# A change to a kernel

A Trainium2 kernel in raw Bass for eight cores. Each change is traced through the code before it is run; then its result is given, and at the end why.

## The inputs

From the reference program:

~~~python
kernel_name = 'mk_adaln_d1_jaxref_1024_23f766'
def setup_inputs(seed: int = 0):
    np.random.seed(seed)
    _w = jnp.asarray
    def _L0_attn_setup():
        import jax, jax.numpy as jnp
        import numpy as np
        DIM = 1024
        B, T = (4, 8192)
        key = jax.random.key(seed)
        ks = jax.random.split(key, 5)
        scale = 1.0 / np.sqrt(DIM)
        x = jax.random.normal(ks[0], (B, T, DIM), dtype=jnp.float32)
        w_in = jax.random.uniform(ks[1], (DIM, DIM), jnp.float32, -scale, scale)
        b_in = jax.random.uniform(ks[2], (DIM,), jnp.float32, -scale, scale)
        a = jnp.zeros((DIM,), jnp.float32)
        b = jnp.ones((DIM,), jnp.float32)
        w_out = jax.random.uniform(ks[3], (DIM, DIM), jnp.float32, -scale, scale)
        b_out = jax.random.uniform(ks[4], (DIM,), jnp.float32, -scale, scale)
        return {'x': x, 'w_in': w_in, 'b_in': b_in, 'a': a, 'b': b, 'w_out': w_out, 'b_out': b_out}
    _L0_attn_in = _L0_attn_setup()
    def _L0_ffn_setup():
        import jax, jax.numpy as jnp
        import numpy as np
        D_MODEL = 1024
        key = jax.random.key(seed)
        k_x, k_w, k_a1, k_a2 = jax.random.split(key, 4)
        x = jax.random.normal(k_x, (4, 2048, D_MODEL), dtype=jnp.float32)
        weight = jax.random.normal(k_w, (D_MODEL, D_MODEL), dtype=jnp.float32) * 0.02
        aux_weight1 = jax.random.normal(k_a1, (D_MODEL, D_MODEL), dtype=jnp.float32) * 0.02
        aux_weight2 = jax.random.normal(k_a2, (D_MODEL, D_MODEL), dtype=jnp.float32) * 0.02
        bias = jnp.zeros((D_MODEL,), dtype=jnp.float32)
        return {'x': x, 'weight': weight, 'aux_weight1': aux_weight1, 'aux_weight2': aux_weight2, 'bias': bias}
    _L0_ffn_in = _L0_ffn_setup()
    _L0_c = _w((lambda *s: np.random.randn(*s).astype(np.float32) * 0.05)(16, 1024))
    _L0_wmod = _w((lambda *s: np.random.randn(*s).astype(np.float32) * 0.05)(1024, 6 * 1024) * (1024 ** -0.5))
    _d = {
        "L0_attn_x": _L0_attn_in["x"],
        "L0_attn_w_in": _L0_attn_in["w_in"],
        "L0_attn_b_in": _L0_attn_in["b_in"],
        "L0_attn_a": _L0_attn_in["a"],
        "L0_attn_b": _L0_attn_in["b"],
        "L0_attn_w_out": _L0_attn_in["w_out"],
        "L0_attn_b_out": _L0_attn_in["b_out"],
        "L0_ffn_weight": _L0_ffn_in["weight"],
        "L0_ffn_aux_weight1": _L0_ffn_in["aux_weight1"],
        "L0_ffn_aux_weight2": _L0_ffn_in["aux_weight2"],
        "L0_ffn_bias": _L0_ffn_in["bias"],
        "L0_c": _L0_c,
        "L0_wmod": _L0_wmod,
    }
    _x0 = _d["L0_attn_x"]
    _d["L0_attn_x"] = jax.random.normal(jax.random.fold_in(jax.random.key(seed), 1), (16, 4096, 1024), dtype=_x0.dtype)
    del _x0
    return _d
~~~

## The kernel

This version passes the check below. Parts that the changes do not touch are left out, as marked.

~~~python
import contextlib
import numpy as np
import concourse.bass as bass
import concourse.mybir as mybir
from concourse.bass_utils import run_bass_kernel_spmd
F32 = mybir.dt.float32
BF16 = mybir.dt.bfloat16
AF = mybir.ActivationFunctionType
ALU = mybir.AluOpType
D = 1024
NCH = 8
SEQ = [(1, 0), (2, 0)]
for _k in range(1, NCH):
    SEQ += [(1, _k), (3, _k - 1), (2, _k)]
SEQ += [(3, NCH - 1)]
NG = len(SEQ)
LATE = (0, NG - 2)
# ... lines 18 to 23 left out
W_QUAD = [0, 2, 3, 1, 0]
O_QUAD = [0, 2, 1, 3]
# ... lines 26 to 28 left out
RES_Q = [3, 1, 2, 0]
APPLY_Q = [0, 1, 3, 2]
G3_PLACE = [1, 3, 0, 2]
def ln_early(n):
    t, k = SEQ[n]
    if t == 1 and k >= 1:
        return 2 * k
    return 1 if n == 1 else None
def ln_ahead(n):
    t, k = SEQ[n]
    return 2 * k + 3 if t == 3 and k + 2 < NCH else None
MOD_AFTER = {4: 0, 5: 1, 6: 2, 7: 3, 8: 4, 9: 5, 10: 6, 12: 7, 13: 8, 14: 9, 15: 10}
MOD_G1 = {(0, 1): 11, (0, 3): 12, (1, 1): 13, (1, 3): 14}
# ... lines 42 to 51 stand in the diff
    return 12 * n + 4 * i + m + 1
EV22, EV12, EV11 = 0, 1, 2
CP1, CP2, CP5 = 0, 1, 2
def build_program():
    nc = bass.Bass("TRN2", target_bir_lowering=False)
    x_h = nc.dram_tensor("x", [NCH, 4, 128, 4, 512], F32, kind="ExternalInput").ap()
    a1_h = nc.dram_tensor("a1t", [4, 128, 4, 512], F32, kind="ExternalInput").ap()
    a2_h = nc.dram_tensor("a2", [4, 128, 4, 512], F32, kind="ExternalInput").ap()
    wt_h = nc.dram_tensor("wt", [4, 128, 4, 512], F32, kind="ExternalInput").ap()
    win_h = nc.dram_tensor("wint", [4, 128, 4, 512], F32, kind="ExternalInput").ap()
    wout_h = nc.dram_tensor("woutt", [4, 128, 4, 512], F32, kind="ExternalInput").ap()
    wmod_h = nc.dram_tensor("wmod", [48, 128, 8, 128], F32, kind="ExternalInput").ap()
    c_h = nc.dram_tensor("ct", [128, 8, 32], F32, kind="ExternalInput").ap()
    sel_h = nc.dram_tensor("sel", [128, 2], F32, kind="ExternalInput").ap()
# ... lines 66 to 72 stand in the diff
        def sb(name, shape, dt=F32):
            return stp.enter_context(nc.sbuf_tensor(name, shape, dt))
        def sem(name):
            return stp.enter_context(nc.semaphore(name))
        XA = sb("XA", [128, 4, 4, 512])
        YB = sb("YB", [128, 4, 4, 512])
        XC = sb("XC", [128, 4, 4, 512])
# ... lines 80 to 82 left out
        XR = sb("XR", [128, 4, 512])
# ... lines 84 to 92 left out
        MOD = sb("MOD", [128, 48, 2])
# ... lines 94 to 101 left out
        W = [stp.enter_context(nc.psum_tensor(f"w{i}", [128, 512], F32)) for i in range(4)]
# ... lines 103 to 126 left out
        s_modv = sem("s_modv")
# ... lines 128 to 131 left out
        s_lo = sem("s_lo")
        s_cp = sem("s_cp")
        s_ev = sem("s_ev")
# ... lines 135 to 142 stand in the diff
        s_stat = sem("s_stat")
        s_row = sem("s_row")
        s_b1 = sem("s_b1")
# ... lines 146 to 168 left out
        def res_scale(n, i, m):
            t, k = SEQ[n]
            ct = [4 + m, m, 4 + m, m][i]
            b = [1, 1, 0, 0][i]
            if t == 1:
                return vecs[:, 1, ct:ct + 1], bb[:, ct:ct + 1]
            if t == 2:
                return MOD[:, 16 + ct, b:b + 1], GAB[:, ct, b:b + 1]
            return 1.0, vecs[:, 4, ct:ct + 1]
        def md_bank(g):
            if g < 11:
# ... lines 180 to 185 stand in the diff
                    sy.wait_ge(s_wlo, j - 2)
                src = (a1_h if j < 5 else wt_h)[W_QUAD[j % 5]]
                sy.dma_start(out=SV[:, j % 3], in_=src).then_inc(s_rw[j % 3], 16)
            def prep_out(w, e):
                z = 7 * w + e
                sy.wait_ge(s_plo, z + 1)
                sy.dma_start(out=ws_d[w, PREP_O[e]].rearrange("p h k c -> p (h k c)"),
                             in_=OST[z % 2].rearrange("p a c -> p (a c)")
                             ).then_inc(s_po[z % 2], 16)
            def weight_load(q):
# ... lines 196 to 199 left out
                if q < 3:
                    sy.wait_ge(s_mm, 4 * (13 + q) + 4)
                else:
                    sy.wait_ge(s_mm, mm_cnt((q - 3) // 7, (q - 3) % 7, 3))
                if o == 0 and SEQ[n][1] == 0:
                    zl = 7 * g + 6
# ... lines 206 to 234 stand in the diff
            raw_load(0)
            sy.dma_start(out=YB[:, 0], in_=a2_h[0]).then_inc(s_yq[0], 16)
            raw_load(1)
            sy.dma_start(out=YB[:, 2], in_=a2_h[2]).then_inc(s_yq[2], 16)
            raw_load(2)
            sy.dma_start(out=YB[:, 1], in_=a2_h[1]).then_inc(s_yq[1], 16)
            sy.dma_start(out=YB[:, 3], in_=a2_h[3]).then_inc(s_yq[3], 16)
            raw_load(3)
            for q in (0, 3, 2, 1):
                sy.dma_start(out=XA[:, q], in_=win_h[q]).then_inc(s_xq[q], 16)
            raw_load(4)
            for i, q in ((0, 0), (1, 2), (2, 1)):
                sy.wait_ge(s_olo, i + 1)
                sy.dma_start(out=YB[:, q], in_=wout_h[q]).then_inc(s_yq[q], 16)
# ... lines 249 to 253 left out
            sy.wait_ge(s_olo, 4)
            sy.dma_start(out=YB[:, 3], in_=wout_h[3]).then_inc(s_yq[3], 16)
# ... lines 256 to 260 left out
            sy.wait_ge(s_plo, 7)
            for q in RES_Q:
                sy.dma_start(out=XA[:, q], in_=x_h[0, q]).then_inc(s_xq[q], 16)
# ... lines 264 to 270 left out
            for n, (t, k) in enumerate(SEQ):
                pt = SEQ[n - 1][0] if n else 0
                for o in range(7):
                    weight_load(7 * n + o + 3)
                    if n == 0 and o < 4:
                        prep_out(2, 2 * o)
# ... lines 277 to 300 stand in the diff
                    gp.wait_ge(s_md, u // 2)
                gp.dma_start(out=WU[u % 2], in_=wmod_h[u]).then_inc(s_mu[u % 2], 16)
            def bounce(l):
                gp.wait_ge(s_row, l + 1)
                gp.dma_start(out=st_d[l % 2], in_=SS[:, 0, 0, :]).then_inc(s_b1, 16)
                gp.wait_ge(s_b1, 16 * (l + 1))
                gp.dma_start(out=NR[:],
                             in_=st_d[l % 2].rearrange("(j r) (p i) -> r p j i", r=32, i=4)[0]
                             ).then_inc(s_b2, 16)
                gp.wait_ge(s_rs, l + 1)
                gp.dma_start(out=mr_d[l % 2].rearrange("j (p i) -> p j i", i=4),
                             in_=NR[:]).then_inc(s_b3, 16)
                gp.wait_ge(s_b3, 16 * (l + 1))
# ... lines 314 to 326 stand in the diff
                for kk in range(4):
                    te.matmul(ps[:], WR[:, wslot, 0, kk, c], OR[:, oslot, 0, kk, :],
                              start=(first and kk == 0), stop=False, skip_group_check=True)
# ... lines 330 to 386 left out
            for n, (t, k) in enumerate(SEQ):
                le = ln_early(n)
                la = ln_ahead(n)
                for o in range(7):
# ... lines 391 to 393 left out
                    for m in range(4):
                        if o == 0:
                            if n == 0:
                                te.wait_ge(s_gev, 24 + m + 1)
                            else:
                                te.wait_ge(s_c21, 4 * (n - 1) + m + 1)
# ... lines 400 to 403 left out
                        elif o == 1:
                            te.wait_ge(s_cp, ev_cnt(n, CP1, m))
                        elif o == 2:
                            if n == 0:
                                te.wait_ge(s_gev, 28 + m + 1)
                            else:
                                te.wait_ge(s_ev, ev_cnt(n - 1, EV11, m))
# ... lines 411 to 414 left out
                            if m == 3 and le is not None:
                                te.wait_ge(s_row, le + 1)
                            if m == 3 and n == NG - 1:
                                te.wait_ge(s_row, LN_LAST + 1)
                        elif o == 3:
                            te.wait_ge(s_cp, ev_cnt(n, CP2, m))
                        elif o == 4:
                            te.wait_ge(s_cp, ev_cnt(n, CP5, m))
                        elif o == 5:
                            te.wait_ge(s_ev, ev_cnt(n, EV22, m))
                        else:
                            te.wait_ge(s_ev, ev_cnt(n, EV12, m))
                            if m == 3 and la is not None:
                                te.wait_ge(s_row, la + 1)
# ... lines 429 to 432 left out
                            mod_step(MOD_G1[o, m])
                        if n == 1 and (o, m) in MOD_G2:
                            te.wait_ge(s_ev, ev_cnt(0, EV11, 3))
# ... lines 436 to 442 stand in the diff
                            te.wait_ge(s_ev, ev_cnt(n, EV12, 3))
                            stats(la, W[3])
                    if n == 1 and o == 1:
                        te.wait_ge(s_mdr, 24)
                        stats(1, W[3])
                if n == 0:
                    te.wait_ge(s_c21, 4)
                    for g in MOD_GAP:
                        mod_step(g)
                if t == 2 and n in LATE:
                    te.wait_ge(s_ev, ev_cnt(n, EV11, 3))
                    stats(LN_LAST, W[3])
        def vector_program(ve):
# ... lines 456 to 465 left out
            def o_lo(i):
                src = (YB if i < 4 else XC)[:, O_QUAD[i % 4]]
# ... lines 468 to 470 left out
            def prep_lo(w, e):
                z = 7 * w + e
                R = (XA, YB, YB)[w]
                ve.wait_ge(s_phi, z + 1)
                if e == 1:
                    ve.scalar_tensor_tensor(prep_dst(z, 1),
                                            R[:, PREP_Q[e]], -1.0, prep_dst(z, 0),
                                            ALU.mult, ALU.subtract).then_inc(s_plo, 1)
                else:
                    ve.tensor_tensor(prep_dst(z, 1), R[:, PREP_Q[e]], prep_dst(z, 0),
                                     ALU.subtract).then_inc(s_plo, 1)
            def prep_s(w, i):
                R = (XA, YB, YB)[w]
                if i == 0:
# ... lines 485 to 488 left out
                    ve.tensor_tensor(R[:, 3], R[:, 1], R[:, 3], ALU.add).then_inc(s_pc, 1)
# ... lines 490 to 496 left out
            def lo(n, o):
                q = 7 * n + o
                ve.wait_ge(s_hi, q + 1)
                ve.tensor_tensor(OR[:, q % 3, 1], t_src(n, o), OR[:, q % 3, 0],
                                 ALU.subtract).then_inc(s_lo, 1)
            def traw(n, i):
                X = src_of(n)
                t, k = SEQ[n]
                if t == 2:
                    ve.wait_ge(s_scan, 4 * k + 4)
                else:
                    ve.wait_ge(s_af, 16 * src_ln(n) + (8, 12, 12, 16)[i])
                if i == 0:
                    if n:
                        ve.wait_ge(s_ev, ev_cnt(n - 1, EV22, 3))
                    ve.tensor_tensor(SV[:, 2], X[:, 1], X[:, 0], ALU.subtract).then_inc(s_t, 1)
                elif i == 1:
                    ve.wait_ge(s_lo, 7 * n + 1)
                    ve.wait_ge(s_t, 4 * n + 1)
                    ve.tensor_tensor(X[:, 0], X[:, 3], SV[:, 2], ALU.subtract).then_inc(s_t, 1)
                elif i == 2:
                    ve.tensor_tensor(X[:, 1], X[:, 3], X[:, 1], ALU.subtract).then_inc(s_t, 1)
                else:
                    ve.tensor_tensor(X[:, 0], X[:, 0], X[:, 2], ALU.subtract).then_inc(s_t, 1)
            def evict(n, e):
                t, k = SEQ[n]
                i = (0, 1, 3)[e]
                ps = (Z, W, W)[e]
                sv = SV[:, (2, 1, 0)[e]]
# ... lines 526 to 532 stand in the diff
                    if t == 3:
                        ve.tensor_tensor(XC[:, G3_PLACE[i], m], ps[m][:], sv[:, m],
                                         ALU.add).then_inc(s_ev, 1)
                    else:
                        dst = YB if t == 1 else XC
                        ve.scalar_tensor_tensor(dst[:, q, m], ps[m][:], res_scale(n, i, m)[0],
                                                sv[:, m], ALU.mult, ALU.add).then_inc(s_ev, 1)
            def scan(n, i):
                k = SEQ[n][1]
                q = RES_Q[i]
                if i == 2:
                    ve.wait_ge(s_c21, 4 * n + 4)
                else:
                    ve.wait_ge(s_ev, ev_cnt(n, (EV22, EV12, None, EV11)[i], 3))
# ... lines 547 to 550 left out
                for m in range(4):
                    ct = 4 * (q // 2) + m
                    last = ve.tensor_tensor_scan(
                        YB[:, q, m], avs[:, ct:ct + 1].broadcast_to([128, 512]),
                        YB[:, q, m], CAR[:, q, m], ALU.mult, ALU.add)
# ... lines 556 to 585 stand in the diff
                b = q % 2
                sq = SQ[:, i % 2]
                if X is XA:
# ... lines 589 to 595 stand in the diff
                if l == 1 and i == 0:
                    ve.wait_ge(s_po[0], 16 * 11)
                    ve.wait_ge(s_po[1], 16 * 10)
                if l or i:
                    ve.wait_ge(s_su, 4 * l + i)
                ve.tensor_tensor(TT[:], X[:, q, 0:2], X[:, q, 2:4], ALU.add)
                ve.wait_ge(s_sq, 4 * l + i + 1)
                mark(ve.tensor_tensor(sq[:, 0:2], sq[:, 0:2], sq[:, 2:4], ALU.add))
                settle()
                if i % 2 == 0:
                    ve.tensor_tensor(SS[:, 0, b], TT[:, 0], TT[:, 1], ALU.add)
                    ve.tensor_tensor(SS[:, 1, b], sq[:, 0], sq[:, 1], ALU.add).then_inc(s_su, 1)
                else:
                    ve.tensor_tensor(TT[:, 0], TT[:, 0], TT[:, 1], ALU.add)
                    mark(ve.tensor_tensor(sq[:, 0], sq[:, 0], sq[:, 1], ALU.add))
                    settle()
                    ve.tensor_tensor(SS[:, 0, b], SS[:, 0, b], TT[:, 0], ALU.add)
                    ve.tensor_tensor(SS[:, 1, b], SS[:, 1, b], sq[:, 0], ALU.add).then_inc(s_su, 1)
            def variance(l):
                ve.wait_ge(s_b2, 16 * (l + 1))
                mark(ve.tensor_tensor(VR[:], NR[:, 0:2], NR[:, 0:2], ALU.mult))
                settle()
                ve.scalar_tensor_tensor(VR[:], NR[:, 2:4], 1e-5, VR[:],
                                        ALU.add, ALU.subtract).then_inc(s_vr, 1)
            def rstd(l):
                ve.wait_ge(s_sd, l + 1)
                ve.reciprocal(NR[:, 2:4], VR[:]).then_inc(s_rs, 1)
            def apply(l, i):
                X = ln_src(l)
                q = APPLY_Q[i]
                b = q % 2
                if i == 0:
# ... lines 628 to 634 stand in the diff
                settle()
                ve.tensor_tensor(X[:, q], X[:, q],
                                 SS[:, 1, b].unsqueeze(1).broadcast_to([128, 4, 512]),
                                 ALU.mult).then_inc(s_ap, 1)
            def plus_one(v):
                ve.tensor_scalar_add(MOD[:, 8 * v:8 * v + 8, :], MOD[:, 8 * v:8 * v + 8, :],
                                     1.0).then_inc(s_modv, 1)
            def clamp(v):
# ... lines 643 to 651 left out
                ve.tensor_tensor(g, MSK[:], SGN[:], ALU.mult).then_inc(s_modv, 1)
# ... lines 653 to 711 left out
            for n, (t, k) in enumerate(SEQ):
                pt = SEQ[n - 1][0] if n else 0
                late_in = n - 1 in LATE
                late = n in LATE
                nx = not late and n + 1 < NG
                le = ln_early(n)
                ll = LN_LAST if k == NCH - 1 else 2 * k + 2
                lp = ln_ahead(n - 1) if n else None
                la = ln_ahead(n)
# ... lines 721 to 731 stand in the diff
                if n == 0:
                    prep_lo(2, 0)
                    prep_lo(2, 1)
                    prep_s(2, 0)
# ... lines 736 to 743 stand in the diff
                    variance(lp)
                lo(n, 3)
# ... lines 746 to 753 stand in the diff
                    prep_lo(2, 2)
                    prep_lo(2, 3)
                    prep_s(2, 1)
                    prep_s(2, 2)
                if lp is not None:
                    apply(lp, 0)
                lo(n, 4)
# ... lines 761 to 767 stand in the diff
                if la is not None:
                    sums(la, 0)
                if n == 0:
# ... lines 771 to 798 stand in the diff
                        traw(n + 1, 0)
                        lo(n + 1, 0)
# ... lines 801 to 813 stand in the diff
                    ve.wait_ge(s_modv, 2)
                    ve.tensor_tensor(GAB[:], MOD[:, 16:24, :],
                                     vecs[:, 3].unsqueeze(2).broadcast_to([128, 8, 2]),
                                     ALU.mult).then_inc(s_modv, 1)
                if nx:
# ... lines 819 to 830 stand in the diff
                    evict(n, EV11)
                    scan(n, 3)
                if n == 1:
                    ve.wait_ge(s_mde, 24)
# ... lines 835 to 843 stand in the diff
                    for i in range(4):
                        apply(LN_LAST, i)
                if late:
                    lo(n + 1, 0)
                    traw(n + 1, 0)
# ... lines 849 to 856 stand in the diff
                if i in W_AFTER:
                    sc.wait_ge(s_mm, 4 * W_AFTER[i] + 4)
                sc.activation(WR[:, W_SLOT[i], 0], SV[:, i % 3], AF.Identity).then_inc(s_whi, 1)
            def o_hi(i):
                if i < 4:
                    sc.wait_ge(s_yq[O_QUAD[i]], 16)
                else:
                    sc.wait_ge(s_gev, 4 * C_QUAD.index(O_QUAD[i - 4]) + 4)
                if i in O_AFTER:
                    sc.wait_ge(s_mm, 4 * O_AFTER[i] + 4)
                src = (YB if i < 4 else XC)[:, O_QUAD[i % 4]]
                sc.activation(OR[:, O_SLOT[i], 0], src, AF.Identity).then_inc(s_ohi, 1)
            def g_evict(g, i):
# ... lines 870 to 874 left out
                for m in range(4):
                    sc.wait_ge(s_mm, 4 * p + m + 1)
                    sc.activation(dst[:, C_QUAD[i], m], bank[m][:],
                                  AF.Identity).then_inc(s_gev, 1)
            def md_evict(g):
                pc, pr = md_bank(min(g, 23))
                if g >= 1:
                    sc.wait_ge(s_mds, g)
                    sc.activation(MOD[:, 2 * g - 2:2 * g, :],
                                  pc[:, 0:4].rearrange("p (a b) -> p a b", b=2),
                                  AF.Identity).then_inc(s_mde, 1)
                if g < 24:
                    sc.wait_ge(s_md, g + 1)
                    sc.activation(MRW[:], pr[:, 0:256].rearrange("p (a b) -> p a b", b=128),
                                  AF.Identity).then_inc(s_mdr, 1)
            def prep_hi(w, e):
# ... lines 891 to 904 left out
                sc.activation(prep_dst(z, 0), R[:, q], AF.Identity,
                              scale=(-1.0 if e == 1 else 1.0)).then_inc(s_phi, 1)
            def hi(n, o):
# ... lines 908 to 920 left out
                sc.activation(OR[:, q % 3, 0], t_src(n, o), AF.Identity).then_inc(s_hi, 1)
            def copies(n, c, m0=0, m1=4):
                i = (3, 1, 0)[c]
                bank = (Z, Z, W)[c]
                for m in range(m0, m1):
                    sc.wait_ge(s_mm, mm_cnt(n, c, m))
                    if c == CP1 and n:
                        sc.wait_ge(s_ev, ev_cnt(n - 1, EV11, m))
                    scale, bias = res_scale(n, i, m)
                    sc.activation(SV[:, c, m], bank[m][:], AF.Identity, scale=scale,
                                  bias=bias).then_inc(s_cp, 1)
            def c21(n):
                t, k = SEQ[n]
# ... lines 934 to 940 stand in the diff
                    if t == 3:
                        a = sc.activation(XC[:, G3_PLACE[2], m], Z[m][:], AF.Tanh,
                                          scale=1.0, bias=bias)
                    else:
                        a = sc.activation((YB if t == 1 else XC)[:, 2, m], Z[m][:], AF.Identity,
                                          scale=scale, bias=bias)
                    a.then_inc(s_c21, 1)
            def tanh(n, e):
# ... lines 949 to 954 stand in the diff
                if l == 0 and i == 0:
                    sc.wait_ge(s_po[1], 16 * 7)
                if l == 1 and i == 0:
                    sc.wait_ge(s_po[1], 16 * 10)
                if X is XA:
# ... lines 960 to 967 stand in the diff
            def row(l, ps):
                sc.wait_ge(s_stat, l + 1)
                sc.activation(SS[:, 0, 0, :], ps[:], AF.Identity).then_inc(s_row, 1)
            def sqrt(l):
                sc.wait_ge(s_vr, l + 1)
                sc.activation(VR[:], VR[:], AF.Sqrt).then_inc(s_sd, 1)
            def affine(l, i):
                X = ln_src(l)
                q = APPLY_Q[i]
                if i == 0 and l == 0:
                    sc.wait_ge(s_modv, 1)
                if i == 0 and l == 2:
                    sc.wait_ge(s_modv, 5)
                sc.wait_ge(s_ap, 4 * l + i + 1)
                v = aff_idx(l)
                for m in range(4):
                    ct = 4 * (q // 2) + m
                    b = q % 2
                    sc.activation(X[:, q, m], X[:, q, m], AF.Identity,
                                  scale=MOD[:, v + 8 + ct, b:b + 1],
                                  bias=MOD[:, v + ct, b:b + 1]).then_inc(s_af, 1)
# ... lines 989 to 1054 left out
            for n, (t, k) in enumerate(SEQ):
                pt = SEQ[n - 1][0] if n else 0
                late_in = n - 1 in LATE
                late = n in LATE
                nx = not late and n + 1 < NG
                le = ln_early(n)
                ll = LN_LAST if k == NCH - 1 else 2 * k + 2
                lp = ln_ahead(n - 1) if n else None
                la = ln_ahead(n)
# ... lines 1064 to 1066 left out
                if n == 1:
                    sc.wait_ge(s_modv, 3)
                copies(n, CP1, 0, 2)
                if n == 0:
                    md_evict(11)
                    prep_hi(2, 1)
                if n == 1:
# ... lines 1074 to 1083 stand in the diff
                    md_evict(23)
                    square(1, 1)
                if n == 0:
                    hi(n, 3)
                    prep_hi(2, 2)
                    copies(n, CP2, 0, 2)
# ... lines 1090 to 1093 left out
                elif n == 1:
                    square(1, 2)
                    copies(n, CP2, 0, 2)
                    md_evict(24)
                    square(1, 3)
# ... lines 1099 to 1107 stand in the diff
                        sqrt(lp)
                    hi(n, 3)
# ... lines 1110 to 1115 stand in the diff
                if n == 0:
                    prep_hi(2, 4)
                    prep_hi(2, 5)
                if lp is not None:
                    copies(n, CP5, 0, 1)
# ... lines 1121 to 1130 stand in the diff
                    copies(n, CP5)
                hi(n, 5)
                if n == 0:
                    prep_hi(2, 6)
# ... lines 1135 to 1174 stand in the diff
                    for i in range(4):
                        affine(LN_LAST, i)
                if late:
# ... lines 1178 to 1183 stand in the diff
        F3 = {}
        for n_, (t_, k_) in enumerate(SEQ):
            if t_ == 3:
                F3[n_] = len(F3)
# ... lines 1188 to 1207 left out
def kernel(**inputs):
# ... lines 1209 to 1226 left out
    for core in range(8):
        xc = x[2 * core:2 * core + 2].reshape(2, NCH, 512, 2, 4, 128)
        ct = cmat[2 * core:2 * core + 2].reshape(2, 8, 128)
        in_maps.append(dict(
            common,
            x=np.ascontiguousarray(xc.transpose(1, 3, 0, 5, 4, 2).reshape(NCH, 4, 128, 4, 512)),
            ct=np.pad(ct.transpose(2, 1, 0), ((0, 0), (0, 0), (0, 30))),
# ... lines 1234 to 1238 left out
~~~

## The check

Each version is built for the chip and then run in the instruction-level simulator with its race detector on. The run must end, and the outputs must be finite and agree with the reference within bounds. A version can fail by a data race, a semaphore race, a deadlock, NaN or inf, wrong values, a read of memory that it has not written, or a refusal by the build. The simulator fills memory that was never written with NaN and refuses most reads of bytes that still belong to an earlier tile.

## Change 1, to the kernel above

~~~diff
--- before.py
+++ after.py
@@ -42,10 +42,6 @@
 MOD_GAP = range(15, 22)
 MOD_G2 = {(0, 1): 22, (0, 3): 23}
 LN_LAST = 2 * NCH - 1
-F_IDX = {}
-for _n, (_t, _k) in enumerate(SEQ):
-    if _t != 1:
-        F_IDX[_n] = len(F_IDX)
 def mm_cnt(n, o, m):
     return 64 + 4 * (7 * n + o) + m + 1
 def ev_cnt(n, i, m):
@@ -66,7 +62,6 @@
     vec_h = nc.dram_tensor("vecs", [128, 5, 8], F32, kind="ExternalInput").ap()
     out_h = nc.dram_tensor("out", [NCH, 4, 128, 4, 512], F32, kind="ExternalOutput").ap()
     ws_d = nc.dram_tensor("ws_d", [3, 7, 128, 2, 4, 512], BF16).ap()
-    x2_d = nc.dram_tensor("x2_d", [2, 4, 128, 4, 512], F32).ap()
     st_d = nc.dram_tensor("st_d", [2, 128, 512], F32).ap()
     mr_d = nc.dram_tensor("mr_d", [2, 4, 512], F32).ap()
     with contextlib.ExitStack() as stp:
@@ -135,8 +130,11 @@
         s_c21 = sem("s_c21")
         s_scan = sem("s_scan")
         s_tanh = sem("s_tanh")
-        s_fin = sem("s_fin")
+        s_acc = [sem(f"s_acc{i}") for i in range(3)]
+        s_add = sem("s_add")
         s_xr = sem("s_xr")
+        s_scl = sem("s_scl")
+        s_oac = [sem(f"s_oac{i}") for i in range(4)]
         s_sto = [sem(f"s_sto{i}") for i in range(4)]
         s_sq = sem("s_sq")
         s_su = sem("s_su")
@@ -180,6 +178,11 @@
                 p = [q for q in MOD_AFTER if MOD_AFTER[q] == g][0]
                 return Z[2:4] if p % 4 in (2, 3) else W[2:4]
             return Z[2:4] if g in MOD_GAP else W[2:4]
+        def x2_ready(eng, k, i):
+            if i == 3:
+                eng.wait_ge(s_add, k + 1)
+            else:
+                eng.wait_ge(s_acc[i], 16 * (k + 1))
         def sync_program(sy):
             def raw_load(j):
                 if j >= 3:
@@ -206,29 +209,16 @@
                     sy.wait_ge(s_po[0], 16 * (zl // 2 + 1))
                     sy.wait_ge(s_po[1], 16 * ((zl + 1) // 2))
                 sy.dma_start(out=WR[:, q % 3], in_=ws_d[g, o]).then_inc(s_wl[q % 3], 16)
-            def xr_load(n, i):
-                t, k = SEQ[n]
-                f = F_IDX[n]
-                if f == 0 and i == 0:
+            def xr_load(k):
+                if k == 0:
                     sy.wait_ge(s_md, 24)
                 else:
-                    sy.wait_ge(s_fin, 4 * f + i)
+                    sy.wait_ge(s_add, k)
+                sy.dma_start(out=XR[:], in_=x_h[k, RES_Q[3]]).then_inc(s_xr, 16)
+            def store(k, i):
+                x2_ready(sy, k, i)
                 q = RES_Q[i]
-                if t == 3:
-                    sy.wait_ge(s_sto[q], 16 * (2 * k + 1))
-                    src = x2_d[k % 2, q]
-                else:
-                    src = x_h[k, q]
-                sy.dma_start(out=XR[:], in_=src).then_inc(s_xr, 16)
-            def store(n, i):
-                t, k = SEQ[n]
-                sy.wait_ge(s_fin, 4 * F_IDX[n] + i + 1)
-                q = RES_Q[i]
-                if t == 2:
-                    sy.dma_start(out=x2_d[k % 2, q], in_=XC[:, q]).then_inc(s_sto[q], 16)
-                else:
-                    pl = G3_PLACE[i]
-                    sy.dma_start(out=out_h[k, q], in_=XC[:, pl]).then_inc(s_sto[pl], 16)
+                sy.dma_start(out=out_h[k, q], in_=XC[:, q]).then_inc(s_sto[q], 16)
             sy.dma_start(out=vecs[:], in_=vec_h).then_inc(s_vec, 16)
             sy.dma_start(out=silc[:], in_=c_h).then_inc(s_vec, 16)
             sy.dma_start(out=sel[:], in_=sel_h).then_inc(s_vec, 16)
@@ -277,24 +267,25 @@
                         if o < 3:
                             prep_out(2, 2 * o + 1)
                     if o == 0 and pt == 2 and n - 1 not in LATE:
-                        store(n - 1, 3)
-                    if o == 1 and pt == 3:
-                        store(n - 1, 3)
+                        store(k - 1, 1)
+                        store(k - 1, 3)
+                        store(k - 1, 2)
                     if t == 1 and o == 5 and k + 1 < NCH:
                         sy.wait_ge(s_lo, 7 * n + 7)
                         for q in RES_Q:
                             sy.dma_start(out=XA[:, q], in_=x_h[k + 1, q]).then_inc(s_xq[q], 16)
-                    if t != 1:
+                    if t == 2:
                         if o == 2:
-                            xr_load(n, 0)
-                        if o >= 4:
-                            store(n, o - 4)
-                            xr_load(n, o - 3)
+                            xr_load(k)
+                        if o == 6:
+                            store(k, 0)
                 if t == 2 and n in LATE:
-                    store(n, 3)
-            store(NG - 1, 3)
+                    store(k, 1)
+                    store(k, 2)
+                    store(k, 3)
             for q in range(4):
-                sy.wait_ge(s_sto[q], 16 * 2 * NCH)
+                sy.wait_ge(s_sto[q], 16 * NCH)
+                sy.wait_ge(s_oac[q], 16 * NCH)
         def pool_program(gp):
             def mod_load(u):
                 if u >= 2:
@@ -314,13 +305,45 @@
                 gp.dma_start(out=SS[:].rearrange("p a b c -> p (a b c)"),
                              in_=mr_d[l % 2].rearrange("j c -> (j c)").partition_broadcast(128)
                              ).then_inc(s_b4, 16)
+            def add_x(n, i):
+                k = SEQ[n][1]
+                if i == 2:
+                    gp.wait_ge(s_c21, 4 * n + 4)
+                else:
+                    gp.wait_ge(s_ev, ev_cnt(n, (EV22, EV12)[i], 3))
+                gp.dma_start(out=XC[:, RES_Q[i]], in_=x_h[k, RES_Q[i]],
+                             accum_op=ALU.add).then_inc(s_acc[i], 16)
+            def add_out(n, i):
+                k = SEQ[n][1]
+                gp.wait_ge(s_scl, 4 * k + i + 1)
+                gp.wait_ge(s_sto[RES_Q[i]], 16 * (k + 1))
+                gp.dma_start(out=out_h[k, RES_Q[i]], in_=XC[:, G3_PLACE[i]],
+                             accum_op=ALU.add).then_inc(s_oac[G3_PLACE[i]], 16)
             for u in range(16):
                 mod_load(u)
             bounce(0)
             for u in range(16, 48):
                 mod_load(u)
-            for l in range(1, LN_LAST + 1):
-                bounce(l)
+            for n, (t, k) in enumerate(SEQ):
+                if n == 1:
+                    bounce(1)
+                if ln_early(n) is not None and n > 1:
+                    bounce(ln_early(n))
+                if t == 3:
+                    if ln_ahead(n) is None:
+                        for i in range(4):
+                            add_out(n, i)
+                    else:
+                        add_out(n, 0)
+                        add_out(n, 1)
+                        bounce(ln_ahead(n))
+                        add_out(n, 2)
+                        add_out(n, 3)
+                if t == 2:
+                    for i in range(3):
+                        add_x(n, i)
+                    if k == NCH - 1:
+                        bounce(LN_LAST)
         def tensor_program(te):
             def block(ps, wslot, oslot, m, first):
                 c = slice(m * 128, m * 128 + 128)
@@ -436,7 +459,7 @@
                             mod_step(MOD_G2[o, m])
                         if n == 1 and (o, m) == (1, 1):
                             mod_step(24)
-                        if o == 1 and m == 2 and le is not None and n > 1:
+                        if o == 2 and m == 1 and le is not None and n > 1:
                             te.wait_ge(s_ev, ev_cnt(n - 1, EV11, 3))
                             stats(le, W[3])
                         if o == 6 and m == 1 and la is not None:
@@ -526,7 +549,7 @@
                 o = (3, 4, 6)[e]
                 q = RES_Q[i]
                 if t == 2 and k >= 1:
-                    ve.wait_ge(s_sto[q], 16 * 2 * k)
+                    ve.wait_ge(s_oac[q], 16 * k)
                 for m in range(4):
                     ve.wait_ge(s_mm, mm_cnt(n, o, m))
                     ve.wait_ge(s_cp, ev_cnt(n, (CP5, CP2, CP1)[e], m))
@@ -556,30 +579,12 @@
                 mark(last)
                 settle()
                 ve.tensor_copy(CAR[:, q], YB[:, q, :, 511:512]).then_inc(s_scan, 1)
-            def add(n, i):
-                q = RES_Q[i]
-                ve.wait_ge(s_xr, 16 * (4 * F_IDX[n] + i + 1))
-                if i == 2:
-                    ve.wait_ge(s_c21, 4 * n + 4)
-                else:
-                    ve.wait_ge(s_ev, ev_cnt(n, (EV22, EV12, None, EV11)[i], 3))
-                ve.tensor_tensor(XC[:, q], XC[:, q], XR[:], ALU.add).then_inc(s_fin, 1)
-            def fin(n, i):
-                pl = G3_PLACE[i]
-                if F3[n] == 0 and i == 0:
-                    ve.wait_ge(s_modv, 5)
-                ve.wait_ge(s_xr, 16 * (4 * F_IDX[n] + i + 1))
-                if i == 2:
-                    ve.wait_ge(s_c21, 4 * n + 4)
-                else:
-                    ve.wait_ge(s_tanh, 3 * F3[n] + (1, 2, None, 3)[i])
-                for m in range(4):
-                    ct = [4 + m, m, 4 + m, m][i]
-                    b = [1, 1, 0, 0][i]
-                    f = ve.scalar_tensor_tensor(XC[:, pl, m], XC[:, pl, m],
-                                                MOD[:, 40 + ct, b:b + 1], XR[:, m],
-                                                ALU.mult, ALU.add)
-                f.then_inc(s_fin, 1)
+            def add(n):
+                k = SEQ[n][1]
+                ve.wait_ge(s_xr, 16 * (k + 1))
+                ve.wait_ge(s_ev, ev_cnt(n, EV11, 3))
+                ve.tensor_tensor(XC[:, RES_Q[3]], XC[:, RES_Q[3]], XR[:],
+                                 ALU.add).then_inc(s_add, 1)
             def sums(l, i):
                 X = ln_src(l)
                 q = RES_Q[i]
@@ -589,7 +594,7 @@
                     ve.wait_ge(s_xq[q], 32 if l == 0 else 16 * ((l + 1) // 2 + 2))
                 else:
                     k = NCH - 1 if l == LN_LAST else (l - 2) // 2
-                    ve.wait_ge(s_fin, 4 * F_IDX[SEQ.index((2, k))] + i + 1)
+                    x2_ready(ve, k, i)
                 if l == 0 and i == 0:
                     ve.wait_ge(s_po[0], 16 * 7)
                     ve.wait_ge(s_po[1], 16 * 7)
@@ -628,7 +633,7 @@
                     ve.wait_ge(s_b4, 16 * (l + 1))
                 if X is XC:
                     k = NCH - 1 if l == LN_LAST else (l - 2) // 2
-                    ve.wait_ge(s_sto[q], 16 * (2 * k + 1))
+                    ve.wait_ge(s_sto[q], 16 * (k + 1))
                 mark(ve.tensor_tensor(X[:, q], X[:, q],
                                       SS[:, 0, b].unsqueeze(1).broadcast_to([128, 4, 512]),
                                       ALU.subtract))
@@ -721,11 +726,12 @@
                 if n and not late_in:
                     evict(n - 1, EV11)
                 if pt == 2 and not late_in:
-                    add(n - 1, 3)
+                    add(n - 1)
                     lo(n, 2)
+                    sums(le, 1)
+                    traw(n, 2)
                     sums(le, 2)
                     sums(le, 3)
-                    traw(n, 2)
                 else:
                     lo(n, 2)
                     traw(n, 2)
@@ -736,8 +742,6 @@
                 if n == 1:
                     for i in range(4):
                         sums(1, i)
-                if pt == 3:
-                    fin(n - 1, 2)
                 if t == 3 and pt == 1:
                     scan(n - 1, 1)
                 if lp is not None:
@@ -746,8 +750,6 @@
                 if lp is not None:
                     rstd(lp)
                 traw(n, 3)
-                if pt == 3:
-                    fin(n - 1, 3)
                 if t == 3 and pt == 1:
                     scan(n - 1, 3)
                 if n == 0:
@@ -761,7 +763,7 @@
                 if lp is not None:
                     apply(lp, 1)
                     apply(lp, 2)
-                if le is not None:
+                if n == 1:
                     variance(le)
                 if t == 3 and pt == 1:
                     scan(n - 1, 2)
@@ -771,28 +773,31 @@
                     prep_lo(2, 4)
                     prep_lo(2, 5)
                     prep_s(2, 3)
-                if le is not None:
+                if n == 1:
                     rstd(le)
                 lo(n, 5)
                 if lp is not None:
                     apply(lp, 3)
-                if le is not None:
+                if n == 1:
+                    apply(le, 0)
+                    apply(le, 1)
+                elif le is not None:
+                    variance(le)
+                    rstd(le)
+                if la is not None:
+                    sums(la, 1)
+                if n == 0:
+                    prep_lo(2, 6)
+                evict(n, EV22)
+                lo(n, 6)
+                if n == 1:
+                    apply(le, 2)
+                elif le is not None:
                     apply(le, 0)
                     apply(le, 1)
                 if la is not None:
-                    sums(la, 1)
-                if n == 0:
-                    prep_lo(2, 6)
-                evict(n, EV22)
-                lo(n, 6)
-                if le is not None:
-                    apply(le, 2)
-                if la is not None:
                     sums(la, 2)
                     sums(la, 3)
-                if t == 2:
-                    add(n, 0)
-                    sums(ll, 0)
                 evict(n, EV12)
                 if nx:
                     if n == 1 or le is None:
@@ -801,13 +806,11 @@
                     else:
                         lo(n + 1, 0)
                         traw(n + 1, 0)
-                if le is not None:
+                if n == 1:
                     apply(le, 3)
-                if t == 2:
-                    add(n, 1)
-                    sums(ll, 1)
-                if t == 3:
-                    fin(n, 0)
+                elif le is not None:
+                    apply(le, 2)
+                    apply(le, 3)
                 if n == 0:
                     ve.wait_ge(s_mde, 12)
                     clamp(2)
@@ -819,12 +822,10 @@
                     traw(n + 1, 1)
                 if t == 1:
                     scan(n, 0)
-                if t == 2:
-                    add(n, 2)
-                if t == 3:
-                    fin(n, 1)
                 if nx:
                     lo(n + 1, 1)
+                if t == 2:
+                    sums(ll, 0)
                 if n == 0:
                     scan(n, 1)
                     scan(n, 2)
@@ -835,9 +836,10 @@
                     plus_one(4)
                     clamp(5)
                 if late and t == 2:
+                    evict(n, EV11)
+                    add(n)
+                    sums(LN_LAST, 1)
                     sums(LN_LAST, 2)
-                    evict(n, EV11)
-                    add(n, 3)
                     sums(LN_LAST, 3)
                     variance(LN_LAST)
                     rstd(LN_LAST)
@@ -849,8 +851,6 @@
                     traw(n + 1, 1)
                     lo(n + 1, 1)
             evict(NG - 1, EV11)
-            fin(NG - 1, 2)
-            fin(NG - 1, 3)
         def scalar_program(sc):
             def w_hi(i):
                 sc.wait_ge(s_rw[i % 3], 16 * (i // 3 + 1))
@@ -934,7 +934,7 @@
                 if n == 0:
                     sc.wait_ge(s_plo, 21)
                 if t == 2 and k >= 1:
-                    sc.wait_ge(s_sto[2], 16 * 2 * k)
+                    sc.wait_ge(s_oac[2], 16 * k)
                 for m in range(4):
                     sc.wait_ge(s_mm, mm_cnt(n, 5, m))
                     scale, bias = res_scale(n, 2, m)
@@ -949,6 +949,21 @@
                 pl = G3_PLACE[(0, 1, 3)[e]]
                 sc.wait_ge(s_ev, ev_cnt(n, e, 3))
                 sc.activation(XC[:, pl], XC[:, pl], AF.Tanh).then_inc(s_tanh, 1)
+            def scale(n, i):
+                k = SEQ[n][1]
+                pl = G3_PLACE[i]
+                if k == 0 and i == 0:
+                    sc.wait_ge(s_modv, 5)
+                if i == 2:
+                    sc.wait_ge(s_c21, 4 * n + 4)
+                else:
+                    sc.wait_ge(s_tanh, 3 * k + (1, 2, None, 3)[i])
+                for m in range(4):
+                    ct = [4 + m, m, 4 + m, m][i]
+                    b = [1, 1, 0, 0][i]
+                    f = sc.activation(XC[:, pl, m], XC[:, pl, m], AF.Identity,
+                                      scale=MOD[:, 40 + ct, b:b + 1])
+                f.then_inc(s_scl, 1)
             def square(l, i):
                 X = ln_src(l)
                 q = RES_Q[i]
@@ -960,8 +975,7 @@
                     sc.wait_ge(s_xq[q], 32 if l == 0 else 16 * ((l + 1) // 2 + 2))
                 else:
                     k = NCH - 1 if l == LN_LAST else (l - 2) // 2
-                    n2 = SEQ.index((2, k))
-                    sc.wait_ge(s_fin, 4 * F_IDX[n2] + i + 1)
+                    x2_ready(sc, k, i)
                 if 4 * l + i >= 2:
                     sc.wait_ge(s_su, 4 * l + i - 1)
                 sc.activation(SQ[:, i % 2], X[:, q], AF.Square).then_inc(s_sq, 1)
@@ -1074,10 +1088,14 @@
                     md_evict(22)
                     square(1, 0)
                 if pt == 2 and not late_in:
-                    square(le, 3)
+                    square(le, 1)
                 if pt == 3:
                     tanh(n - 1, EV11)
                 copies(n, CP1, 2, 4)
+                if pt == 2 and not late_in:
+                    square(le, 2)
+                if pt == 3:
+                    scale(n - 1, 2)
                 if n == 0:
                     md_evict(12)
                 if n == 1:
@@ -1099,9 +1117,8 @@
                     copies(n, CP2, 2, 4)
                     hi(n, 3)
                 elif le is not None:
-                    copies(n, CP2, 0, 3)
-                    row(le, W[3])
-                    copies(n, CP2, 3, 4)
+                    copies(n, CP2)
+                    square(le, 3)
                     hi(n, 3)
                 else:
                     if lp is not None:
@@ -1110,6 +1127,8 @@
                     if la is not None:
                         square(la, 0)
                     copies(n, CP2)
+                    if pt == 3:
+                        scale(n - 1, 3)
                 hi(n, 4)
                 if n == 1:
                     row(1, W[3])
@@ -1121,10 +1140,14 @@
                     affine(lp, 0)
                     copies(n, CP5, 1, 4)
                     affine(lp, 1)
-                elif le is not None:
+                elif n == 1:
                     copies(n, CP5, 0, 2)
                     sqrt(le)
                     copies(n, CP5, 2, 4)
+                elif le is not None:
+                    copies(n, CP5, 0, 1)
+                    row(le, W[3])
+                    copies(n, CP5, 1, 4)
                 else:
                     if la is not None:
                         square(la, 1)
@@ -1135,40 +1158,50 @@
                 if lp is not None:
                     affine(lp, 2)
                     affine(lp, 3)
-                if le is not None:
+                if n == 1:
                     affine(le, 0)
+                elif le is not None:
+                    sqrt(le)
                 if la is not None:
                     square(la, 2)
                 hi(n, 6)
-                if le is not None:
+                if n == 1:
                     affine(le, 1)
+                elif le is not None:
+                    affine(le, 0)
                 if t == 3:
                     tanh(n, EV22)
                 if la is not None:
                     square(la, 3)
-                if t == 2:
-                    square(ll, 0)
                 if nx:
                     hi(n + 1, 0)
-                if le is not None:
+                if n == 1:
                     affine(le, 2)
+                elif le is not None:
+                    affine(le, 1)
                 if t == 3:
+                    scale(n, 0)
                     tanh(n, EV12)
                 c21(n)
-                if t == 2:
-                    square(ll, 1)
                 if nx:
                     hi(n + 1, 1)
-                if le is not None:
+                if n == 1:
+                    affine(le, 3)
+                elif le is not None:
+                    affine(le, 2)
                     affine(le, 3)
                 if la is not None:
                     row(la, W[3])
+                if t == 3:
+                    scale(n, 1)
                 if t == 2:
-                    square(ll, 2)
+                    square(ll, 0)
                 if n == 0:
                     for g in MOD_GAP:
                         md_evict(g)
                 if late and t == 2:
+                    square(LN_LAST, 1)
+                    square(LN_LAST, 2)
                     square(LN_LAST, 3)
                     row(LN_LAST, W[3])
                     sqrt(LN_LAST)
@@ -1178,6 +1211,8 @@
                     hi(n + 1, 0)
                     hi(n + 1, 1)
             tanh(NG - 1, EV11)
+            scale(NG - 1, 2)
+            scale(NG - 1, 3)
         def prep_dst(z, h):
             v = OST[z % 2].rearrange("p a c -> p (a c)")
             return v[:, 2048 * h:2048 * h + 2048].rearrange("p (k c) -> p k c", c=512)
~~~

### Trace

1. The diff, in order.
 - `F_IDX`, `x2_d` and `s_fin` go. `s_acc[3]`, `s_add`, `s_scl`, `s_oac[4]` and `x2_ready` come.
 - Sync: `xr_load(k)` only for quadrant `RES_Q[3]`; `store(k, i)` writes x2 straight to `out_h`; the final waits become `16 * NCH` on `s_sto` and `s_oac`.
 - Pool: accumulating DMAs `add_x` (x into XC) and `add_out` (XC into `out_h`), interleaved with `bounce`.
 - Tensor: early `stats(le, W[3])` moves from (o 1, m 2) to (o 2, m 1).
 - Vector: `fin` goes, `add` is cut to one quadrant, `sums`, `variance`, `rstd` and `apply` of `le` move later.
 - Scalar: `scale` added; `square`, `row`, `sqrt` and `affine` of `le` move later, with n = 1 kept separate.

2. Does `add_out` meet a complete `out_h`? It waits `s_sto[RES_Q[i]]` at `16 * (k + 1)`, and chunk k's store is the only earlier writer of that block. For k = 0: `store(0, 0)` at n = 1, o = 6; the other three at n = 2, o = 0. The Trainium skill says an accumulating DMA must wait for the earlier DMA's semaphore on the same bytes, and issues such DMAs from GpSimd. Both conditions hold.

3. Can `add_x` race? For n = 1, i = 0 it waits `ev_cnt(1, EV22, 3)` = 12 + 0 + 3 + 1 = 16, after the last write of XC quadrant 3; i = 1 waits 20; i = 2 waits `s_c21` = 8. Each `s_acc[i]` has one DMA per chunk, and its readers (`sums`, `square`, `store`) use `x2_ready` at `16 * (k + 1)`. `apply` waits `s_sto[q]` before overwriting. Ordered.

4. Is XC reused too soon? A group 2 eviction to q waits `s_oac[q]` at `16 * k`. `add_out` increments `s_oac[G3_PLACE[i]]`, the quadrant it reads: i = 0..3 gives 1, 3, 0, 2. Each quadrant gets 16 per chunk, so k = 1 waits for 16, exactly chunk 0's read. Closed by that index.

5. Does `stats(le)` at o 2 collide in W[3]? It waits EV11 of n - 1; the copy pattern puts o = 0 and o = 1 in Z, and o = 2, m = 3 waits `s_row` at `le + 1`. `row(le)` comes after CP5's m = 0. `square(le, 3)` needs CP2 only, already issued by the tensor queue at o = 1. No cycle there.

6. Pool order at n = 3: `add_out(3, 0)`, `add_out(3, 1)`, `bounce(3)`. `scale(3, 0)` and `scale(3, 1)` lie in group 3's scalar code and need its own evictions, not `bounce(3)`. `variance(3)` comes at n = 4. That order is consistent.

7. Now the moved affines, first met at n = 2, which is (1, 1), so `le` = 2. The following group n + 1 = 3 is (3, 0), whose source is XC after LN 2. Scalar order after the change, from `hi(2, 6)`:
 `affine(2, 0)`, `hi(3, 0)`, `affine(2, 1)`, `c21(2)`, `hi(3, 1)`, `affine(2, 2)`, `affine(2, 3)`.
 Before the change it was `affine(2, 0)`, `hi(2, 6)`, `affine(2, 1)`, `hi(3, 0)`, `affine(2, 2)`, `c21(2)`, `hi(3, 1)`, `affine(2, 3)`. So `hi(3, 1)` lost `affine(2, 2)` ahead of it, and `hi(3, 0)` lost `affine(2, 1)`.

8. Is `hi(3, 0)` satisfied by `affine(2, 0)` alone? `traw` i = 1 overwrites `X[:, 0]` only after `s_lo` at `7 * n + 1`, that is after `lo(n, 0)`; so product 0 reads raw `X[:, 0]`. `APPLY_Q[0]` = 0 delivers that quadrant. Plausibly enough.

9. Which operand does `hi(3, 1)` read? `t_src` and `hi`'s waits are left out, so the products are reconstructed from the printed lines. `traw` gives T1 = X1 - X0 in `SV[:, 2]`, T2 = X3 - T1 in `X[:, 0]`, T3 = X3 - X1 in `X[:, 1]`, T4 = T2 - X2 in `X[:, 0]`: the Winograd operands. Banks: Z takes products 0, 1, 3, 5; W takes 2, 4, 6. The outputs are Z after 0 (copied) plus W after 6; Z after 1 (copied) plus W after 4; Z after 3 plus product 2 (copied); Z after 5.

10. Could product 1 use T1 instead, which needs only the first two affines? The last Z value is C21 = P1 + P6 + P7 and the fourth product. It contains P6, the product with T2, and not P5, the product with T1. Product 2 sits in W and is copied under the name `CP5`: that is P5, with T1. Thus product 1 is P6 and reads T2. The vector order agrees: `traw(n + 1, 1)` stands ahead of `lo(n + 1, 1)`.

11. What does T2 need? `traw(3, 1)` waits `s_af` at `16 * src_ln(n) + (8, 12, 12, 16)[i]`. With LN 2 that is 32 + 12 = 44. Each `affine` adds 4, and l = 0 and 1 give 32. After `affine(2, 0)` and `affine(2, 1)` the count is 40. The value 44 comes only from `affine(2, 2)`, which handles `APPLY_Q[2]` = 3, the X3 that T2 reads.

12. Follow the queues. Scalar reaches `hi(3, 1)` and must have T2, hence `traw(3, 1)`. Vector passes `traw(3, 0)` (needs 40), `apply(2, 2)` and `apply(2, 3)`, then stops at `traw(3, 1)` on `s_af` 44. `affine(2, 2)` is behind `hi(3, 1)` on Scalar, and the Trainium skill calls that engine's queue strict FIFO. Each waits for the other; no other engine increments `s_af`. If the unseen `hi` lacked the wait, T2 would be read unordered, but a pre-existing handoff of a Vector result to Scalar must carry one.

13. Does n = 1 avoid this? Its branch keeps `affine(1, 2)` before `c21` and `hi(2, 1)`, so it passes. The late group runs all four affines first. The cycle therefore begins at n = 2 and would recur at each (1, k).

14. Weighing: the accumulating DMAs, stores and bank moves close by their waits. The cycle at n = 2 does not depend on timing; a race from a missing hidden wait is a remote alternative. The forecast is a deadlock between Scalar at `hi(3, 1)` and Vector at `traw(3, 1)`.

Verdict before the run: it deadlocks (chance of passing: 6 in 100).

### Result

The version deadlocked.

~~~text
DeadlockException: Deadlock detected!
simulate(): machine quiescent with 5 timeline(s) still parked — deadlock:
  Core 0: DVE waits for ACT, ACT waits for DVE.
  Core 0: DVE is stuck at I-12051 (EventSemaphore, just before kernel.py:539): s_af (Sem170) is 40 and must be >= 44. ACT I-14926 (Activation, kernel.py:1000) would add 1, but comes 3 instructions after I-14923, where ACT is stuck; 215 more instructions would add to it.
  Core 0: ACT is stuck at I-14923 (EventSemaphore, just before kernel.py:921): s_t (Sem135) is 13 and must be >= 14. DVE I-12054 (TensorTensor, kernel.py:539) would add 1, but comes 3 instructions after I-12051, where DVE is stuck; 82 more instructions would add to it.
  Core 0: SP is stuck at I-205 (EventSemaphore, just before kernel.py:211): s_mm (Sem134) is 152 and must be >= 156. PE I-3575 (Matmult, kernel.py:356) would add 1, but comes 14 instructions after I-3561, where PE is stuck; 583 more instructions would add to it.
  Core 0: PE is stuck at I-3561 (EventSemaphore, just before kernel.py:351): s_lo (Sem137) is 22 and must be >= 23. DVE I-12064 (TensorTensor, kernel.py:523) would add 1, but comes 13 instructions after I-12051, where DVE is stuck; 145 more instructions would add to it.
  Core 0: PL is stuck at I-720 (EventSemaphore, just before kernel.py:320): s_scl (Sem148) is 0 and must be >= 1. ACT I-15000 (Activation, kernel.py:964) would add 1, but comes 77 instructions after I-14923, where ACT is stuck; 31 more instructions would add to it.
~~~

## Why change 1 failed

Another version passed the same check. Against the failing version:

~~~diff
--- before.py
+++ after.py
@@ -804,12 +804,11 @@
                         traw(n + 1, 0)
                         lo(n + 1, 0)
                     else:
+                        apply(le, 2)
                         lo(n + 1, 0)
                         traw(n + 1, 0)
-                if n == 1:
-                    apply(le, 3)
-                elif le is not None:
-                    apply(le, 2)
+                        apply(le, 3)
+                if n == 1:
                     apply(le, 3)
                 if n == 0:
                     ve.wait_ge(s_mde, 12)
@@ -1179,6 +1178,7 @@
                     affine(le, 2)
                 elif le is not None:
                     affine(le, 1)
+                    affine(le, 2)
                 if t == 3:
                     scale(n, 0)
                     tanh(n, EV12)
@@ -1188,7 +1188,6 @@
                 if n == 1:
                     affine(le, 3)
                 elif le is not None:
-                    affine(le, 2)
                     affine(le, 3)
                 if la is not None:
                     row(la, W[3])
~~~

The cause is a wait cycle between Vector and Scalar at group n = 2, the first `t == 1` group with k >= 1, for LN 2. Scalar now issues `affine(le, 2)` after `hi(n + 1, 1)`. That `hi` waits on `s_t`: 13 is 4 · 3 + 1, so `traw(3, 0)` is done and 14 needs `traw(3, 1)`. Vector's `traw(3, 1)` first waits `s_af` at 16 · 2 + 12 = 44. Each `affine` adds 4, so 32 plus `affine(2, 0)` and `affine(2, 1)` gives 40. The four increments to 44 belong to `affine(2, 2)`, behind the stuck `hi` on Scalar's in-order queue. SP, PE and Pool are parked downstream.

In the passing kernel `affine(le, 2)` stood before `c21(n)` and `hi(n + 1, 1)`.

The repair's second and third hunks move `affine(le, 2)` back ahead of that `hi`. The first brings `apply(le, 2)` ahead of `lo(n + 1, 0)` and leaves `apply(le, 3)` behind `traw(n + 1, 0)`, so `s_ap` for the third quadrant comes earlier; the cycle does not need that move. The cycle is removed, not hidden.

A chip would hang too: the waits are real semaphore waits, and the skill pages call the ScalarE and VectorE queues strict FIFO.

The trace in hindsight. The forecast was right and by the right cause. Steps 11 and 12 decided it: 44 needed, 40 reached, `affine(2, 2)` behind `hi(3, 1)`; the message prints both numbers.

Step 7's two orders hold when recounted against the diff. Step 5 is false in "`square(le, 3)` needs CP2 only": `square` also waits on `x2_ready`, which for i = 3 is `s_add`, and on `s_su`.

Steps 9 and 10 inferred `hi`'s operand and step 12 its wait, since the lines that state them are left out; the `s_t` wait of 14 settles both. Step 5's "No cycle there" and step 8's "Plausibly enough" were lightly argued; the repair leaves those lines alone and passes.

To carry over. When work is moved later on one in-order queue, check for each instruction it now follows whether that instruction waits on another engine that in turn needs the moved work's count.
